# Layer-1 attention: tensor-engine start-up wait on the DMAs that set constant rows and clear scratch memory

A Trainium2 kernel in raw Bass, reviewed for correctness before it was run.

## The reference

~~~python
import numpy as np
import jax
import jax.numpy as jnp
def _softmax(x, axis=-1):
    return jax.nn.softmax(x, axis=axis)
def _gelu(x):
    return jax.nn.gelu(x, approximate=True)
def _silu(x):
    return jax.nn.silu(x)
def _sigmoid(x):
    return jax.nn.sigmoid(x)
def _layernorm(x, axis=-1, eps=1e-05):
    m = jnp.mean(x, axis=axis, keepdims=True)
    v = jnp.var(x, axis=axis, keepdims=True)
    return (x - m) / jnp.sqrt(v + eps)
def _scatter_add(tgt, idx, src, axis=0):
    return tgt.at[idx].add(src)
def _segment_sum(src, seg, n):
    return jax.ops.segment_sum(src, seg, n)
kernel_name = 'mk_adaln_d2_jaxref_r8_c3ef0d'
def setup_inputs(seed: int=0):
    np.random.seed(seed)
    _w = jnp.asarray
    def _L0_attn_setup():
        import jax, jax.numpy as jnp
        import numpy as np
        D = 128
        key = jax.random.key(seed)
        ks = jax.random.split(key, 5)
        x = jax.random.normal(ks[0], (4, 256, D), dtype=jnp.float32)
        Wqkv = jax.random.normal(ks[1], (D, 3 * D), dtype=jnp.float32) * D ** (-0.5)
        bqkv = jnp.zeros((3 * D,), dtype=jnp.float32)
        Wout = jax.random.normal(ks[2], (D, D), dtype=jnp.float32) * D ** (-0.5)
        bout = jnp.zeros((D,), dtype=jnp.float32)
        return {'x': x, 'Wqkv': Wqkv, 'bqkv': bqkv, 'Wout': Wout, 'bout': bout}
    _L0_attn_in = _L0_attn_setup()
    def _L0_ffn_setup():
        import jax, jax.numpy as jnp
        import numpy as np
        BLOCK = 16
        _GRID = jnp.array([0.0, 0.5, 1.0, 1.5, 2.0, 3.0, 4.0, 6.0], dtype=jnp.float32)
        _MID = jnp.array([0.25, 0.75, 1.25, 1.75, 2.5, 3.5, 5.0], dtype=jnp.float32)
        def fp4_quant_dequant(x):
            shape = x.shape
            xb = x.reshape(shape[:-1] + (shape[-1] // BLOCK, BLOCK))
            scale = jnp.max(jnp.abs(xb), axis=-1, keepdims=True) / 6.0
            scale = jnp.maximum(scale, jnp.float32(1e-12))
            xn = xb / scale
            idx = jnp.searchsorted(_MID, jnp.abs(xn))
            q = _GRID[idx] * jnp.sign(xn) * scale
            return q.reshape(shape)
        def fp4_linear(x, w):
            xq = fp4_quant_dequant(x)
            wq = fp4_quant_dequant(w)
            return jnp.einsum('bsk,nk->bsn', xq, wq)
        key = jax.random.key(seed)
        k1, k2, k3, k4 = jax.random.split(key, 4)
        H, I = (128, 352)
        x = jax.random.normal(k1, (4, 512, H), dtype=jnp.float32)
        w_gate = jax.random.normal(k2, (I, H), dtype=jnp.float32) * 0.02
        w_up = jax.random.normal(k3, (I, H), dtype=jnp.float32) * 0.02
        w_down = jax.random.normal(k4, (H, I), dtype=jnp.float32) * 0.02
        return {'x': x, 'w_gate': w_gate, 'w_up': w_up, 'w_down': w_down}
    _L0_ffn_in = _L0_ffn_setup()
    _L0_c = _w((lambda *s: np.random.randn(*s).astype(np.float32) * 0.05)(8, 128))
    _L0_wmod = _w((lambda *s: np.random.randn(*s).astype(np.float32) * 0.05)(128, 6 * 128) * 128 ** (-0.5))
    def _L1_attn_setup():
        import jax, jax.numpy as jnp
        import numpy as np
        _J6 = jnp.array([[0, 0, 0, 0, 0, 1], [0, 0, 0, 0, -1, 0], [0, 0, 0, 1, 0, 0], [0, 0, 1, 0, 0, 0], [0, -1, 0, 0, 0, 0], [1, 0, 0, 0, 0, 0]], dtype=jnp.float32)
        _PI = jnp.array([0, 0, 0, 1, 1, 2])
        _PJ = jnp.array([1, 2, 3, 2, 3, 3])
        def exterior(p1, p2):
            L = p1[..., _PI] * p2[..., _PJ] - p1[..., _PJ] * p2[..., _PI]
            n = jnp.clip(jnp.linalg.norm(L, axis=-1, keepdims=True), 1e-12)
            return L / n
        key = jax.random.key(seed)
        ks = jax.random.split(key, 8)
        B, T, D, H = (2, 256, 128, 16)
        pd = 4
        s = 0.02
        return {'x': jax.random.normal(ks[0], (B, T, D), jnp.float32), 'w_qkv': jax.random.normal(ks[1], (3 * D, D), jnp.float32) * s, 'b_qkv': jnp.zeros((3 * D,), jnp.float32), 'w1_write': jax.random.normal(ks[2], (pd * H, D), jnp.float32) * s, 'w2_write': jax.random.normal(ks[3], (pd * H, D), jnp.float32) * s, 'w1_read': jax.random.normal(ks[4], (pd * H, D), jnp.float32) * s, 'w2_read': jax.random.normal(ks[5], (pd * H, D), jnp.float32) * s, 'w_out': jax.random.normal(ks[6], (D, D), jnp.float32) * s, 'b_out': jnp.zeros((D,), jnp.float32), 'decay_logits': jnp.full((H,), 4.6, jnp.float32), 'bias_scale': jnp.full((H,), 0.1, jnp.float32)}
    _L1_attn_in = _L1_attn_setup()
    def _L1_ffn_setup():
        import jax, jax.numpy as jnp
        import numpy as np
        D_IN, D_HID = (128, 512)
        def _ternary(key, shape):
            return jax.random.randint(key, shape, -1, 2).astype(jnp.float32)
        def _tlin(x, w, s):
            return jnp.einsum('bsi,oi->bso', x, w) * s
        key = jax.random.key(seed)
        ks = jax.random.split(key, 12)
        inv = lambda fan: 1.0 / np.sqrt(fan).astype(np.float32)
        return {'x': jax.random.normal(ks[0], (4, 256, D_IN), dtype=jnp.float32), 'w1_w': _ternary(ks[1], (D_HID, D_IN)), 'w1_s': jax.random.uniform(ks[2], (D_HID,), dtype=jnp.float32) * inv(D_IN), 'w2_w': _ternary(ks[3], (D_HID, D_IN)), 'w2_s': jax.random.uniform(ks[4], (D_HID,), dtype=jnp.float32) * inv(D_IN), 'h1_w': _ternary(ks[5], (D_HID, D_HID)), 'h1_s': jax.random.uniform(ks[6], (D_HID,), dtype=jnp.float32) * inv(D_HID), 'h2_w': _ternary(ks[7], (D_HID, D_HID)), 'h2_s': jax.random.uniform(ks[8], (D_HID,), dtype=jnp.float32) * inv(D_HID), 'w3_w': _ternary(ks[9], (D_IN, D_HID)), 'w3_s': jax.random.uniform(ks[10], (D_IN,), dtype=jnp.float32) * inv(D_HID)}
    _L1_ffn_in = _L1_ffn_setup()
    _L1_c = _w((lambda *s: np.random.randn(*s).astype(np.float32) * 0.05)(8, 128))
    _L1_wmod = _w((lambda *s: np.random.randn(*s).astype(np.float32) * 0.05)(128, 6 * 128) * 128 ** (-0.5))
    _d = {'L0_attn_x': _L0_attn_in['x'], 'L0_attn_Wqkv': _L0_attn_in['Wqkv'], 'L0_attn_bqkv': _L0_attn_in['bqkv'], 'L0_attn_Wout': _L0_attn_in['Wout'], 'L0_attn_bout': _L0_attn_in['bout'], 'L0_ffn_w_gate': _L0_ffn_in['w_gate'], 'L0_ffn_w_up': _L0_ffn_in['w_up'], 'L0_ffn_w_down': _L0_ffn_in['w_down'], 'L0_c': _L0_c, 'L0_wmod': _L0_wmod, 'L1_attn_w_qkv': _L1_attn_in['w_qkv'], 'L1_attn_b_qkv': _L1_attn_in['b_qkv'], 'L1_attn_w1_write': _L1_attn_in['w1_write'], 'L1_attn_w2_write': _L1_attn_in['w2_write'], 'L1_attn_w1_read': _L1_attn_in['w1_read'], 'L1_attn_w2_read': _L1_attn_in['w2_read'], 'L1_attn_w_out': _L1_attn_in['w_out'], 'L1_attn_b_out': _L1_attn_in['b_out'], 'L1_attn_decay_logits': _L1_attn_in['decay_logits'], 'L1_attn_bias_scale': _L1_attn_in['bias_scale'], 'L1_ffn_w1_w': _L1_ffn_in['w1_w'], 'L1_ffn_w1_s': _L1_ffn_in['w1_s'], 'L1_ffn_w2_w': _L1_ffn_in['w2_w'], 'L1_ffn_w2_s': _L1_ffn_in['w2_s'], 'L1_ffn_h1_w': _L1_ffn_in['h1_w'], 'L1_ffn_h1_s': _L1_ffn_in['h1_s'], 'L1_ffn_h2_w': _L1_ffn_in['h2_w'], 'L1_ffn_h2_s': _L1_ffn_in['h2_s'], 'L1_ffn_w3_w': _L1_ffn_in['w3_w'], 'L1_ffn_w3_s': _L1_ffn_in['w3_s'], 'L1_c': _L1_c, 'L1_wmod': _L1_wmod}
    _x0 = _d['L0_attn_x']
    _d['L0_attn_x'] = jax.random.normal(jax.random.fold_in(jax.random.key(seed), 1), (8, 512, 128), dtype=_x0.dtype)
    del _x0
    return _d
def reference(L0_attn_x, L0_attn_Wqkv, L0_attn_bqkv, L0_attn_Wout, L0_attn_bout, L0_ffn_w_gate, L0_ffn_w_up, L0_ffn_w_down, L0_c, L0_wmod, L1_attn_w_qkv, L1_attn_b_qkv, L1_attn_w1_write, L1_attn_w2_write, L1_attn_w1_read, L1_attn_w2_read, L1_attn_w_out, L1_attn_b_out, L1_attn_decay_logits, L1_attn_bias_scale, L1_ffn_w1_w, L1_ffn_w1_s, L1_ffn_w2_w, L1_ffn_w2_s, L1_ffn_h1_w, L1_ffn_h1_s, L1_ffn_h2_w, L1_ffn_h2_s, L1_ffn_w3_w, L1_ffn_w3_s, L1_c, L1_wmod):
    def _L0_attn_ref(x, Wqkv, bqkv, Wout, bout):
        import jax, jax.numpy as jnp
        import numpy as np
        D = 128
        d = x.shape[-1]
        scale = d ** (-0.5)
        qkv = x @ Wqkv + bqkv
        q, k, v = jnp.split(qkv, 3, axis=-1)
        attn = jnp.einsum('bsd,btd->bst', q, k) * scale
        attn = jax.nn.softmax(attn, axis=-1)
        out = jnp.einsum('bst,btd->bsd', attn, v)
        return out @ Wout + bout
    def _L0_ffn_ref(x, w_gate, w_up, w_down):
        import jax, jax.numpy as jnp
        import numpy as np
        BLOCK = 16
        _GRID = jnp.array([0.0, 0.5, 1.0, 1.5, 2.0, 3.0, 4.0, 6.0], dtype=jnp.float32)
        _MID = jnp.array([0.25, 0.75, 1.25, 1.75, 2.5, 3.5, 5.0], dtype=jnp.float32)
        def fp4_quant_dequant(x):
            shape = x.shape
            xb = x.reshape(shape[:-1] + (shape[-1] // BLOCK, BLOCK))
            scale = jnp.max(jnp.abs(xb), axis=-1, keepdims=True) / 6.0
            scale = jnp.maximum(scale, jnp.float32(1e-12))
            xn = xb / scale
            idx = jnp.searchsorted(_MID, jnp.abs(xn))
            q = _GRID[idx] * jnp.sign(xn) * scale
            return q.reshape(shape)
        def fp4_linear(x, w):
            xq = fp4_quant_dequant(x)
            wq = fp4_quant_dequant(w)
            return jnp.einsum('bsk,nk->bsn', xq, wq)
        gate = fp4_linear(x, w_gate)
        y = fp4_linear(x, w_up)
        h = jax.nn.silu(gate) * y
        return fp4_linear(h, w_down)
    def _L1_attn_ref(x, w_qkv, b_qkv, w1_write, w2_write, w1_read, w2_read, w_out, b_out, decay_logits, bias_scale):
        import jax, jax.numpy as jnp
        import numpy as np
        _J6 = jnp.array([[0, 0, 0, 0, 0, 1], [0, 0, 0, 0, -1, 0], [0, 0, 0, 1, 0, 0], [0, 0, 1, 0, 0, 0], [0, -1, 0, 0, 0, 0], [1, 0, 0, 0, 0, 0]], dtype=jnp.float32)
        _PI = jnp.array([0, 0, 0, 1, 1, 2])
        _PJ = jnp.array([1, 2, 3, 2, 3, 3])
        def exterior(p1, p2):
            L = p1[..., _PI] * p2[..., _PJ] - p1[..., _PJ] * p2[..., _PI]
            n = jnp.clip(jnp.linalg.norm(L, axis=-1, keepdims=True), 1e-12)
            return L / n
        B, T, D = x.shape
        H = decay_logits.shape[0]
        dh = D // H
        pd = w1_write.shape[0] // H
        scale = dh ** (-0.5)
        qkv = (x @ w_qkv.T + b_qkv).reshape(B, T, 3, H, dh)
        qkv = jnp.transpose(qkv, (2, 0, 3, 1, 4))
        q, k, v = (qkv[0], qkv[1], qkv[2])
        std_logits = jnp.einsum('bhqd,bhkd->bhqk', q, k) * scale
        x_prev = jnp.concatenate([jnp.zeros((B, 1, D), x.dtype), x[:, :-1]], axis=1)
        w1 = (x_prev @ w1_write.T).reshape(B, T, H, pd)
        w2 = (x @ w2_write.T).reshape(B, T, H, pd)
        write_lines = exterior(w1, w2)
        r1 = (x @ w1_read.T).reshape(B, T, H, pd)
        r2 = (x @ w2_read.T).reshape(B, T, H, pd)
        read_lines = exterior(r1, r2)
        J_write = jnp.einsum('bthi,ij->bthj', write_lines, _J6)
        incidence = jnp.einsum('bqhp,bkhp->bhqk', read_lines, J_write)
        decays = jax.nn.sigmoid(decay_logits)
        pos = jnp.arange(T, dtype=x.dtype)
        diffs = pos[:, None] - pos[None, :]
        past = diffs > 0
        diffs_pos = jnp.where(past, diffs, 0.0)
        weights = decays[:, None, None] ** diffs_pos[None] * past[None].astype(x.dtype)
        bias = incidence * weights[None] * bias_scale[None, :, None, None]
        logits = std_logits + bias
        causal_mask = diffs < 0
        logits = jnp.where(causal_mask[None, None], -jnp.inf, logits)
        attn = jax.nn.softmax(logits, axis=-1)
        out = jnp.einsum('bhqk,bhkd->bqhd', attn, v).reshape(B, T, D)
        return out @ w_out.T + b_out
    def _L1_ffn_ref(x, w1_w, w1_s, w2_w, w2_s, h1_w, h1_s, h2_w, h2_s, w3_w, w3_s):
        import jax, jax.numpy as jnp
        import numpy as np
        D_IN, D_HID = (128, 512)
        def _ternary(key, shape):
            return jax.random.randint(key, shape, -1, 2).astype(jnp.float32)
        def _tlin(x, w, s):
            return jnp.einsum('bsi,oi->bso', x, w) * s
        h = jax.nn.silu(_tlin(x, w1_w, w1_s)) * _tlin(x, w2_w, w2_s)
        h = jax.nn.gelu(_tlin(h, h1_w, h1_s), approximate=False)
        h = jax.nn.gelu(_tlin(h, h2_w, h2_s), approximate=False)
        return _tlin(h, w3_w, w3_s)
    x = L0_attn_x
    mod = (_silu(L0_c) @ L0_wmod).reshape(L0_c.shape[0], 6, 1, -1)
    sa, ca, ga, sb, cb, gb = (mod[:, 0], mod[:, 1], mod[:, 2], mod[:, 3], mod[:, 4], mod[:, 5])
    ga = (2 * (ga >= 0) - 1) * jnp.maximum(jnp.abs(ga), 0.25)
    gb = (2 * (gb >= 0) - 1) * jnp.maximum(jnp.abs(gb), 0.25)
    h = _layernorm(x, axis=-1) * (1 + ca) + sa
    x = x + ga * _L0_attn_ref(h, L0_attn_Wqkv, L0_attn_bqkv, L0_attn_Wout, L0_attn_bout)
    h = _layernorm(x, axis=-1) * (1 + cb) + sb
    x = x + gb * _L0_ffn_ref(h, L0_ffn_w_gate, L0_ffn_w_up, L0_ffn_w_down)
    mod = (_silu(L1_c) @ L1_wmod).reshape(L1_c.shape[0], 6, 1, -1)
    sa, ca, ga, sb, cb, gb = (mod[:, 0], mod[:, 1], mod[:, 2], mod[:, 3], mod[:, 4], mod[:, 5])
    ga = (2 * (ga >= 0) - 1) * jnp.maximum(jnp.abs(ga), 0.25)
    gb = (2 * (gb >= 0) - 1) * jnp.maximum(jnp.abs(gb), 0.25)
    h = _layernorm(x, axis=-1) * (1 + ca) + sa
    x = x + ga * _L1_attn_ref(h, L1_attn_w_qkv, L1_attn_b_qkv, L1_attn_w1_write, L1_attn_w2_write, L1_attn_w1_read, L1_attn_w2_read, L1_attn_w_out, L1_attn_b_out, L1_attn_decay_logits, L1_attn_bias_scale)
    h = _layernorm(x, axis=-1) * (1 + cb) + sb
    x = x + gb * _L1_ffn_ref(h, L1_ffn_w1_w, L1_ffn_w1_s, L1_ffn_w2_w, L1_ffn_w2_s, L1_ffn_h1_w, L1_ffn_h1_s, L1_ffn_h2_w, L1_ffn_h2_s, L1_ffn_w3_w, L1_ffn_w3_s)
    return x
_drawn_inputs = setup_inputs
def setup_inputs(seed=0):
    import zlib
    import numpy as np
    out = dict(_drawn_inputs(seed))
    spreads = {'L0_attn_bqkv': (0.0, 0.1),
     'L0_attn_bout': (0.0, 0.1),
     'L1_attn_b_qkv': (0.0, 0.1),
     'L1_attn_b_out': (0.0, 0.1),
     'L1_attn_decay_logits': (4.599999904632568, 0.2),
     'L1_attn_bias_scale': (0.10000000149011612, 0.2)}
    factors = {}
    for name, (base, spread) in spreads.items():
        noise = np.random.default_rng([zlib.crc32(name.encode()), seed]).standard_normal(out[name].shape)
        drawn = base * np.exp(spread * noise) if base else spread * noise
        out[name] = jnp.asarray(drawn.astype(out[name].dtype))
    for name, factor in factors.items():
        out[name] = (out[name] * factor).astype(out[name].dtype)
    return out
~~~

## The kernel before

This version failed with a semaphore race:

~~~text
SemaphoreRace: PE (I-3656) waits for semaphore $184 3_ones >= 320, which can be met by SP (I-3087) (incremented it to 16), SP (I-3088) (incremented it to 32), SP (I-3089) (incremented it to 48), SP (I-3090) (incremented it to 64), SP (I-3091) (incremented it to 80), SP (I-3092) (incremented it to 96), SP (I-3093) (incremented it to 112), SP (I-3094) (incremented it to 128), SP (I-3095) (incremented it to 144), SP (I-3096) (incremented it to 160), SP (I-3097) (incremented it to 176), SP (I-3098) (incremented it to 192), SP (I-3099) (incremented it to 208), SP (I-3100) (incremented it to 224), SP (I-3101) (incremented it to 240), SP (I-3102) (incremented it to 256), SP (I-3103) (incremented it to 272), SP (I-3104) (incremented it to 288), SP (I-3105) (incremented it to 304), SP (I-3106) (incremented it to 320) and also by SP (I-3091) (incremented it to 80), SP (I-3092) (incremented it to 96), SP (I-3093) (incremented it to 112), SP (I-3094) (incremented it to 128), SP (I-3095) (incremented it to 144), SP (I-3096) (incremented it to 160), SP (I-3097) (incremented it to 176), SP (I-3098) (incremented it to 192), SP (I-3099) (incremented it to 208), SP (I-3100) (incremented it to 224), SP (I-3101) (incremented it to 240), SP (I-3102) (incremented it to 256), SP (I-3103) (incremented i [cut]
~~~

Parts that the change does not touch are left out, as marked.

~~~python
from contextlib import ExitStack
import concourse.bass as bass
import numpy as np
from concourse import mybir
F32 = mybir.dt.float32
F16 = mybir.dt.float16
BF16 = mybir.dt.bfloat16
I32 = mybir.dt.int32
ACT = mybir.ActivationFunctionType
ALU = mybir.AluOpType
AX = mybir.AxisListType
P = 128
B, T, D = 8, 512, 128
NT = T // P
FF = 352
HID = 512
NO = HID // P
H, DH = 16, 8
NL = 6
EPS = 1e-5
FP4_MAX = 6.0
BELOW_ONE = 1.0 - 2.0 ** -24
ROUND_HALF = 1.5 * 2.0 ** 22
GROUPS = (("ga0", "bg0", "cb0", "sb0"), ("gb0",), ("ga1", "bg1", "gb1"))
# ... lines 25 to 33 left out
class Chip:
    def __init__(self, nc, ctx):
        self.nc, self.ctx = nc, ctx
        self.pe, self.dve, self.act, self.pool, self.sp = nc.tensor, nc.vector, nc.scalar, nc.gpsimd, nc.sync
        self.psum = ctx.enter_context(nc.psum_tensor("bank", [P, 8 * 512], F32))[:, :]
        self.bank = [self.banks(i, 1) for i in range(8)]
        self.s_gate, self.gates = ctx.enter_context(nc.semaphore("s_gate")), 0
    def sb(self, name, cols, dt=F32, rows=P, at=None):
        return (at or self.ctx).enter_context(self.nc.sbuf_tensor(name, [rows, cols], dt))[:, :]
    def banks(self, i, n):
        return self.psum[:, i * 512:(i + n) * 512]
    def signals(self, stage, names, at=None):
        return [(at or self.ctx).enter_context(self.nc.semaphore(f"{stage}_{n}")) for n in names.split()]
# ... lines 47 to 240 left out
def attention0(c, t, sh):
    pe, dve, act, pool, sp, bank = c.pe, c.dve, c.act, c.pool, c.sp, c.bank
    own = ExitStack()
    with own:
        sb = lambda *a, **k: c.sb(*a, at=own, **k)
        SCALE = float(D) ** -0.5
        TOTAL = B * NT
# ... lines 248 to 255 left out
        E_ = [sb(f"E{i}", T) for i in range(3)]
        PT = [sb(f"PT{i}", NT * T) for i in range(2)]
# ... lines 258 to 494 left out
def ffn0(c, t, sh):
    pe, dve, act, pool, sp, bank = c.pe, c.dve, c.act, c.pool, c.sp, c.bank
    own = ExitStack()
    with own:
        sb = lambda *a, **k: c.sb(*a, at=own, **k)
        FP = 3 * P
        HALVES = 2 * B
# ... lines 502 to 513 left out
        PIECES = (0, P, FF - P)
# ... lines 515 to 747 left out
def attention1(c, t, sh):
    nc, pe, dve, act, pool, sp, bank = c.nc, c.pe, c.dve, c.act, c.pool, c.sp, c.bank
    own = ExitStack()
    with own:
        sb = lambda *a, **k: c.sb(*a, at=own, **k)
        SCALE = float(DH) ** -0.5
        NR, KX = NL * H, T * (NT - 1) // 2
        VH = DH + 1
        NP4 = 4 * 4 * H
        HEADS, G, RING, LAG, NV = B * H, 4, 4, 8, 3
        GROUPS_ = HEADS // G
        LAST = HEADS + LAG + 4 * G
        R_NEAR = 3 * NL
        R_STD, R_DEC, R_LINES = R_NEAR + 3 * DH, R_NEAR + 3 * DH + 3 * NL, R_NEAR + 3 * DH + 6 * NL
        R_MAX = R_LINES + 3
        HB = P // 2
        PAIRS = [(k, a) for k in range(NT) for a in range(k + 1, NT)]
        BY_ROW = [(0, 2), (1, 2), (0, 3), (1, 3), (0, 1), (2, 3)]
        NP = len(PAIRS)
        SEG = NT + NP
        MAX_UNIT = 2.0 ** 15
        off = [P * a * (a - 1) // 2 for a in range(NT + 1)]
        s_w, s_wb, s_edge = c.signals("3", "w wb edge")
        s_iota, s_sig, s_clamp, s_ln, s_dk, s_dec, s_zero, s_ones, s_W, s_Wm, s_past = c.signals("3", "iota sig clamp ln dk dec zero ones W Wm past")
        s_arg, s_half, s_mask = c.signals("3", "arg half mask")
        s_stats, s_aggr, s_ve, s_rstd, s_shift, s_xh = c.signals("3", "stats aggr ve rstd shift xh")
# ... lines 774 to 783 left out
        scr = {n: nc.dram_tensor(f"scr_{n}", [2, r, H, w], F16, kind="Internal").ap()
# ... lines 785 to 798 left out
        W, WT = sb("W", H * HB), sb("WT", H * HB)
        maskq, maskk = sb("maskq", P, dt=BF16), sb("maskk", HB, dt=BF16)
        Dq, Dk = sb("Dq", P, rows=NR), sb("Dk", KX // 2, rows=NR)
        QO = [sb(f"QO{i}", G * T, dt=F16) for i in range(RING)]
        KB = [sb(f"KB{i}", G * T, dt=F16) for i in range(RING)]
        KC = [sb(f"KC{i}", G * T, dt=F16) for i in range(RING)]
        KA = [sb(f"KA{i}", G * KX, dt=F16) for i in range(RING)]
        ET = [sb(f"ET{i}", SEG * P) for i in range(8)]
        NE = len(ET)
# ... lines 808 to 817 left out
        Y = oT
# ... lines 819 to 827 left out
        HALVES = (slice(0, HB), slice(HB, P))
        def place(n):
            return n // G % RING, n % G
        def group_at(n, after):
            q, r = divmod(n - after - G - LAG, G)
            return q if r == 0 and 0 <= q < GROUPS_ else None
        AHEAD = 11
# ... lines 835 to 847 left out
        def on_sp():
# ... lines 849 to 854 left out
            def keep_std(b):
                p = b % 2
                sp.wait_ge(s_std, 2 * b + 2)
                if b >= 2:
                    for i in range(RING):
                        sp.wait_ge(s_fetch[i], 64 * (b - 1))
                s4 = rows_of(std, 4)
# ... lines 862 to 879 left out
            def fetch(g):
                i, b = g % RING, g // RING
                if g % RING == 0:
                    sp.wait_ge(s_wstd, 160 * (b + 1))
                    sp.wait_ge(s_wline, 224 * (b + 1))
                if g >= RING:
                    sp.wait_ge(s_ownT, G * (g - RING + 1))
                    sp.wait_ge(s_offT, G * (g - RING + 1))
                for dst, r0, n, k0, k1 in ((QO, 0, "q", 0, R_MAX), (KC, R_DEC, "k", R_STD, R_DEC), (KB, 0, "k", 0, R_STD), (KA, R_NEAR, "a", 0, R_DEC - R_NEAR)):
                    sp.dma_start(dst[i][r0:r0 + k1 - k0, :].rearrange("p (h t) -> p h t", h=G), scr[n][b % 2][k0:k1, G * i:G * (i + 1), :]).then_inc(s_fetch[i], 16)
            def set_maxima(g):
                sp.wait_ge(s_mrow, g + 1)
                sp.dma_start(QO[g % RING][R_LINES:R_MAX, :], mrow[g % 2]).then_inc(s_mset[g % 2], 16)
            sp.wait_ge(s_zero, 1 + 4 * RING)
            for i in range(RING):
                sp.dma_start(KB[i][R_LINES:R_MAX, :], units).then_inc(s_ones, 16)
                for x in range(2):
                    sp.dma_start(KA[i][R_LINES:R_MAX, x * G * KX // 2:(x + 1) * G * KX // 2], units[:, 0:G * KX // 2]).then_inc(s_ones, 16)
                for p in range(2):
                    sp.dma_start(scr["q"][p][R_LINES:R_MAX, G * i:G * (i + 1), :], KC[0][0:3, :].rearrange("p (h t) -> p h t", h=G)).then_inc(s_ones, 16)
            for n in ("q", "k"):
                for p in range(2):
                    sp.dma_start(scr[n][p][0:R_NEAR].rearrange("r (g h) t -> (r g) (h t)", g=H // G), KC[0][0:R_NEAR * H // G, :]).then_inc(s_ones, 16)
            sp.wait_ge(s_ones, 5 * RING * 16 + 64)
            keep_std(0)
            keep_lines(0)
# ... lines 906 to 908 left out
            for g in range(GROUPS_):
                b, x = divmod(g, RING)
                if x == 2 and b + 1 < B:
                    keep_lines(b + 1)
# ... lines 913 to 1006 left out
            yield
            act.wait_ge(s_xT, b + 1)
            if b:
                act.wait_ge(s_line, 2 * b)
            act.activation(hT[:, 1:T + 1], psA, ACT.Identity, bias=sh.chan["sa1"][:, b:b + 1], scale=sh.chan["ca1"][:, b:b + 1]).then_inc(s_hT, 1)
            yield
            for j in range(2):
                act.wait_ge(s_qkmm, 2 * b + j + 1)
                if j == 0 and b:
                    act.wait_ge(s_L, b)
                act.activation(x32[j], psA, ACT.Identity, bias=bqk[:, j:j + 1], scale=SCALE if j == 0 else 1.0).then_inc(s_x32, 1)
                yield
            act.wait_ge(s_vmm, b + 1)
            if b >= NV:
                act.wait_ge(s_pv, 4 * (b - NV + 1))
            act.activation(vv[b % NV][:, 0:NT * H * VH].rearrange("p (i h e) -> p i h e", i=NT, h=H)[:, :, :, 0:DH],
                           psA.rearrange("p (i h e) -> p i h e", i=NT, h=H), ACT.Copy).then_inc(s_vv, 1)
            yield
            for s in range(2):
                act.wait_ge(s_line, 2 * b + s + 1)
                if s == 0 and b:
                    act.wait_ge(s_mult, 2 * b)
                    act.wait_ge(s_dlo, 2 * b)
                act.activation(part(cp, s), psA, ACT.Copy).then_inc(s_cp, 1)
                yield
            yield from blank(6)
            for j in range(2):
                act.wait_ge(s_LT, 2 * b + j + 1)
                if j == 0 and b:
                    act.wait_ge(s_wline, 224 * b)
                act.activation(part(raw, 2 - 2 * j), psA[0:NR, :], ACT.Copy).then_inc(s_raw, 1)
                yield
                act.wait_ge(s_dec32, 2 * b + j + 1)
                act.activation(part(dk, 0, KX) if j == 0 else part(dq, 0), dk32 if j == 0 else dq32, ACT.Copy)
                act.activation(part(dkn if j == 0 else dqn, 0, T // 2), dkn32 if j == 0 else dqn32, ACT.Copy).then_inc(s_d16, 1)
                yield
        def operands_pool(b):
            yield from blank(2)
            pool.wait_ge(s_ve, b + 1)
            if b:
                pool.wait_ge(s_xh, b)
            pool.tensor_tensor(sh.rstd, sh.ve, sh.neghalf[:, 0:NT], ALU.pow).then_inc(s_rstd, 1)
            pool.wait_ge(s_rstd, b + 1)
            pool.tensor_tensor(shift, nmean, sh.rstd, ALU.mult).then_inc(s_shift, 1)
            yield from blank(3)
            for j in range(2):
                pool.wait_ge(s_x32, 2 * b + j + 1)
                if j == 0 and b:
                    pool.wait_ge(s_wstd, 160 * b)
                pool.tensor_copy(part(std, 2 * j), x32[j]).then_inc(s_hi, 1)
                pool.wait_ge(s_hi, 2 * b + j + 1)
                pool.tensor_tensor(part(std, 2 * j + 1), x32[j], part(std, 2 * j), ALU.subtract).then_inc(s_std, 1)
                yield
            yield from blank(2)
            points = cp.rearrange("p (t f c h) -> p t f c h", t=NT, f=4, c=4)
            Mv = M.rearrange("p (s w i h) -> p s w i h", s=8, w=2, i=NL)
            Lv = L.rearrange("p (s i h) -> p s i h", s=8, i=NL)
            pool.wait_ge(s_cp, 2 * b + 2)
            pool.wait_ge(s_std, 2 * b + 2)
            for j in range(2):
                p1, p2 = points[:, :, 2 * j], points[:, :, 2 * j + 1]
                for x, i0 in ((0, 0), (1, 3), (2, 5)):
                    n = 3 - x
                    one = lambda q: q[:, :, x:x + 1, :].to_broadcast([P, NT, n, H])
                    to = Mv[:, NT * j:NT * (j + 1), :, i0:i0 + n, :]
                    pool.tensor_tensor(to[:, :, 0], p2[:, :, x + 1:4, :], one(p1), ALU.mult)
                    g_ = pool.tensor_tensor(to[:, :, 1], p1[:, :, x + 1:4, :], one(p2), ALU.mult)
                g_.then_inc(s_mult, 1)
                yield
            w, r = slice(0, NT), slice(NT, 2 * NT)
            pool.wait_ge(s_mult, 2 * b + 2)
            if b:
                pool.wait_ge(s_LT, 2 * b)
            pool.tensor_tensor(Lv[:, w], Mv[:, w, 0], Mv[:, w, 1], ALU.subtract)
            pool.tensor_tensor(Lv[:, r, 0:6:5], Mv[:, r, 1, 0:6:5], Mv[:, r, 0, 0:6:5], ALU.subtract)
            pool.tensor_tensor(Lv[:, r, 1:5:3], Mv[:, r, 0, 1:5:3], Mv[:, r, 1, 1:5:3], ALU.subtract)
            pool.tensor_tensor(Lv[:, r, 2], Mv[:, r, 1, 3], Mv[:, r, 0, 3], ALU.subtract)
            pool.tensor_tensor(Lv[:, r, 3], Mv[:, r, 1, 2], Mv[:, r, 0, 2], ALU.subtract).then_inc(s_L, 1)
            pool.wait_ge(s_L, b + 1)
            if b:
                pool.wait_ge(s_d16, 2 * b)
            pool.tensor_tensor(sq, L, L, ALU.mult).then_inc(s_sq, 1)
            yield
            pool.wait_ge(s_rn, b + 1)
            for i in range(3):
                for k, (x_, y_) in enumerate(((rn, rn), (nh, n2))):
                    pool.tensor_tensor(nh, x_, y_, ALU.mult).then_inc(s_newton, 1)
                    pool.wait_ge(s_newton, 12 * b + 4 * i + k + 1)
                pool.tensor_scalar(nh, nh, -0.5, 1.5, ALU.mult, ALU.add).then_inc(s_newton, 1)
                pool.wait_ge(s_newton, 12 * b + 4 * i + 3)
                pool.tensor_tensor(rn, rn, nh, ALU.mult).then_inc(s_newton, 1)
                pool.wait_ge(s_newton, 12 * b + 4 * i + 4)
                if i < 2:
                    yield
            pool.tensor_tensor(Lv, Lv, rn.rearrange("p (s o h) -> p s o h", s=8, o=1).to_broadcast([P, 8, NL, H]), ALU.mult).then_inc(s_Ln, 1)
            yield from blank(3)
            for j in range(2):
                width, x32_, x16, near32, near = (KX, dk32, dk, dkn32, dkn) if j == 0 else (T, dq32, dq, dqn32, dqn)
                pool.wait_ge(s_d16, 2 * b + j + 1)
                pool.tensor_tensor(part(x16, 1, width), x32_, part(x16, 0, width), ALU.subtract)
                pool.tensor_tensor(part(near, 1, T // 2), near32, part(near, 0, T // 2), ALU.subtract).then_inc(s_dlo, 1)
                yield from blank(2)
        def on_pe():
            def block(x, n, a):
                i, h = place(n)
                return x[i][:, h * T + a * P:h * T + (a + 1) * P]
            def decayed(n, k, a):
                i, h = place(n)
                at = h * KX + off[a] + k * P
                return KA[i][:, at:at + P]
            def incidences(n):
                if n % G == 0:
                    pe.wait_ge(s_fetch[n // G % RING], 64 * (n // H + 1))
                if n:
                    pe.wait_ge(s_ra, n)
                for a in range(NT):
                    for z in HALVES:
                        m = pe.matmul(psD[z, a * P + HB:(a + 1) * P], block(QO, n, a)[:, z], block(KC, n, a)[:, z], start=a == 0, stop=False, skip_group_check=True)
                m.then_inc(s_inc, 1)
            def on_diagonal(n):
                pe.wait_ge(s_wq, n + 1)
                for a in range(NT):
                    q, k = block(QO, n, a), block(KB, n, a)
                    pe.matmul(psD[HB:P, a * P:(a + 1) * P], q[:, HB:P], k, start=False, stop=False, skip_group_check=True)
                    pe.matmul(psD[0:HB, a * P + HB:(a + 1) * P], q[:, 0:HB], k[:, 0:HB], start=False, stop=False, skip_group_check=True)
                pe.matmul(tiles(psD), sh.identh, over(maskq, NT), start=False, stop=True, skip_group_check=True).then_inc(s_own, 1)
            def below(n):
                if n:
                    pe.wait_ge(s_rc, n)
                for x, (k, a) in enumerate(BY_ROW):
                    m = pe.matmul(psX[:, x * P:(x + 1) * P], block(QO, n, a), decayed(n, k, a), start=True, stop=True, skip_group_check=True)
                m.then_inc(s_off, 1)
            def incidences_by_key(n):
                if n:
                    pe.wait_ge(s_expd, n)
                for a in range(NT):
                    for z in HALVES:
                        m = pe.matmul(psDT[z, a * P:a * P + HB], block(KC, n, a)[:, z], block(QO, n, a)[:, z], start=a == 0, stop=False, skip_group_check=True)
                m.then_inc(s_incT, 1)
            def on_diagonal_by_key(n):
                pe.wait_ge(s_wk, n + 1)
                for a in range(NT):
                    q, k = block(QO, n, a), block(KB, n, a)
                    pe.matmul(psDT[0:HB, a * P:(a + 1) * P], k[:, 0:HB], q, start=False, stop=False, skip_group_check=True)
                    pe.matmul(psDT[HB:P, a * P:a * P + HB], k[:, HB:P], q[:, HB:P], start=False, stop=False, skip_group_check=True)
                pe.matmul(half(psDT, 0), sh.identh, over(maskk, NT), start=False, stop=True, skip_group_check=True).then_inc(s_ownT, 1)
            def below_by_key(n):
                if n % G == 0:
                    pe.wait_ge(s_mset[n // G % 2], 16 * (n // G // 2 + 1))
                if n:
                    pe.wait_ge(s_expo, n)
                for x, (k, a) in enumerate(PAIRS):
                    m = pe.matmul(psXT[:, x * P:(x + 1) * P], decayed(n, k, a), block(QO, n, a), start=True, stop=True, skip_group_check=True)
                m.then_inc(s_offT, 1)
            def turn_maxima(g):
                pe.wait_ge(s_split, 5 * (g + 1))
                if g:
                    pe.wait_ge(s_mrow, g)
                pe.matmul(psM, m16[g % 2], ident16, start=True, stop=True).then_inc(s_mT, 1)
            def values(q, k):
                b = q // 4
                if k == 0:
                    pe.wait_ge(s_expd, G * (q + 1))
                    pe.wait_ge(s_expo, G * (q + 1))
                    if q:
                        pe.wait_ge(s_O, q)
                at, first = k * P, NT + sum(NT - 1 - x for x in range(k))
                for c0, c1, e0 in ((at, at + P, at), (at + P, T, first * P)):
                    if c0 < c1:
                        for n in range(G * q, G * q + G):
                            h = n % H
                            r, v0 = 32 * (h % 4), (k * H + h) * VH
                            m = pe.matmul(psO[r:r + 32, c0:c1], vv[b % NV][:, v0:v0 + 32], ET[n % NE][:, e0:e0 + c1 - c0],
                                          start=c0 == 0, stop=k == NT - 1, skip_group_check=True)
                if k == NT - 1:
                    m.then_inc(s_pv, 1)
            def turn_out(q):
                pe.wait_ge(s_oS, q + 1)
                for i in range(NT):
                    m = pe.transpose(psO[:, i * P:(i + 1) * P], oS[:, i * P:(i + 1) * P], sh.ident)
                m.then_inc(s_oT, 1)
            def turn_rows(b):
                pe.wait_ge(s_O, 4 * b + 4)
                if b + 3 < B:
                    pe.wait_ge(s_cp, 2 * (b + 3) + 2)
                else:
                    pe.wait_ge(s_rawlo, 2 * B)
                if b:
                    pe.wait_ge(s_Y, b)
                for i in range(NT):
                    m = pe.transpose(psA[:, i * P:(i + 1) * P], O[:, i * P:(i + 1) * P], sh.ident)
                m.then_inc(s_OT, 1)
            def project(b):
                pe.wait_ge(s_rows, b + 1)
                for i in range(NT):
                    m = pe.matmul(psA[:, i * D:(i + 1) * D], oT[:, i * P:(i + 1) * P], wo, start=True, stop=True)
                m.then_inc(s_proj, 1)
            pe.wait_ge(s_w, 48)
            pe.wait_ge(s_wb, 80)
            step(operands_pe(0), 30)
            pe.wait_ge(s_ones, 5 * RING * 16)
            pe.wait_ge(s_edge, 1)
            pe.wait_ge(s_mask, 1)
            side = sides(operands_pe)
            incidences(0)
            for n in range(LAST):
                j = n - LAG
                if n < HEADS:
                    on_diagonal(n)
                q = group_at(n, 1)
                if q is not None:
                    values(q, 0)
                q = group_at(n, 2)
                if q is not None:
                    values(q, 1)
                q = group_at(n, 3)
                if q is not None:
                    values(q, 2)
                    values(q, 3)
                q = group_at(n, 4)
                if q is not None:
                    turn_out(q)
                b = rows_at(n, 0)
                if b is not None:
                    turn_rows(b)
                b = rows_at(n, 1)
                if b is not None:
                    project(b)
                side(n)
                if 0 <= j < HEADS:
                    incidences_by_key(j)
                if n < HEADS:
                    below(n)
                if n + 1 < HEADS:
                    incidences(n + 1)
                if 0 <= j < HEADS:
                    on_diagonal_by_key(j)
                if 0 <= j + 1 < HEADS:
                    below_by_key(j + 1)
                g, x = divmod(n - 5, G)
                if x == 0 and 0 <= g < GROUPS_:
                    turn_maxima(g)
        def on_dve():
            def weigh(n):
                h = n % H
                dve.wait_ge(s_inc, n + 1)
                dve.tensor_tensor(half(psD, 1), half(psD, 1), over(W[:, h * HB:(h + 1) * HB], NT), ALU.mult).then_inc(s_wq, 1)
            def weigh_by_key(n):
                h = n % H
                dve.wait_ge(s_incT, n + 1)
                dve.tensor_tensor(half(psDT, 0), half(psDT, 0), over(WT[:, h * HB:(h + 1) * HB], NT), ALU.mult).then_inc(s_wk, 1)
            def largest_on_diagonal(n):
                g, x = divmod(n, G)
                dve.wait_ge(s_own, n + 1)
                dve.tensor_reduce(tiles(mo[g % 2][:, x * NT * NT:(x + 1) * NT * NT])[:, :, 0], tiles(psD), AX.X, ALU.max).then_inc(s_ra, 1)
            def largest_below(n):
                g, x = divmod(n, G)
                to = tiles(mo[g % 2][:, x * NT * NT:(x + 1) * NT * NT])
                dve.wait_ge(s_off, n + 1)
                dve.tensor_reduce(to[:, 2:4, 1:3], psX[:, 0:T].rearrange("p (a k c) -> p a k c", a=2, k=2), AX.X, ALU.max).then_inc(s_rb, 1)
                dve.tensor_reduce(mo[g % 2][:, x * NT * NT + 5:x * NT * NT + 16:10], tiles(psX[:, T:NP * P], 2), AX.X, ALU.max).then_inc(s_rc, 1)
                if x == G - 1:
                    dve.wait_ge(s_rc, n + 1)
                    if g >= 2:
                        dve.wait_ge(s_split, 5 * (g - 1))
                    dve.tensor_reduce(mx[g % 2], tiles(mo[g % 2], G * NT), AX.X, ALU.max).then_inc(s_mx, 1)
            def normalise(q):
                g4 = q % 4
                pv = psO.rearrange("p (i j e) -> p i j e", i=NT, j=4)
                rv = rs.rearrange("p (i j o) -> p i j o", i=NT, j=4)
                dve.wait_ge(s_oT, q + 1)
                dve.reciprocal(rv, pv[:, :, :, DH:DH + 1]).then_inc(s_rcp, 1)
                dve.wait_ge(s_rcp, q + 1)
                if g4 == 0 and q:
                    dve.wait_ge(s_OT, q // 4)
                dve.tensor_tensor(O.rearrange("p (i j e) -> p i j e", i=NT, j=H)[:, :, 4 * g4:4 * g4 + 4, :],
                                  pv[:, :, :, 0:DH], rv.to_broadcast([P, NT, 4, DH]), ALU.mult).then_inc(s_O, 1)
            def residual(b):
                dve.wait_ge(s_proj, b + 1)
                if b:
                    dve.wait_ge(s_add, b)
                dve.tensor_tensor(tiles(Y), tiles(psA), over(sh.row("ga1", b), NT), ALU.mult).then_inc(s_Y, 1)
            dve.memset(units, MAX_UNIT).then_inc(s_zero, 1)
            for i in range(RING):
                for x in (QO, KB, KC, KA):
                    dve.memset(x[i].bitcast(I32), 0).then_inc(s_zero, 1)
            dve.wait_ge(s_sig, 1)
            dve.wait_ge(s_iota, 1)
            for x in (lg, lgc):
                dve.tensor_scalar(x, x, 2.0 ** -60, None, ALU.max)
            for x, to in zip(D0, D0h):
                for z in HALVES:
                    v = dve.tensor_scalar(to[z, :], x[z, z], 0.0, None, ALU.max)
            v.then_inc(s_clamp, 1)
            dve.memset(hT[:, 0:1], 0.0)
            dve.wait_ge(s_w, 48)
            dve.tensor_scalar(bqk[:, 0:1], bqk[:, 0:1], SCALE, None, ALU.mult)
            dve.tensor_copy(ident16, sh.ident)
            for x in mo:
                dve.memset(x, -3e38)
            for x in vv:
                dve.memset(x, 1.0)
            for x in ET:
                v = dve.memset(half(x[HB:P, 0:T], 0), 0.0)
            v.then_inc(s_edge, 1)
            dve.wait_ge(s_ln, 1)
            dve.wait_ge(s_clamp, 1)
            for w, d in zip((W, WT), D0h):
                dve.tensor_tensor(tiles(w, H), over(d, H), each(lg, HB), ALU.mult).then_inc(s_arg, 1)
            dve.wait_ge(s_edge, 1)
            side = operands_dve(0)
            step(side, 2)
            dve.wait_ge(s_dk, 1)
            dve.tensor_scalar(Dq, Dq, bsc, None, ALU.mult).then_inc(s_dec, 1)
            dve.wait_ge(s_past, 3)
            for x in HALVES:
                for y, to in zip(past, pasth):
                    v = dve.tensor_copy(to[x, :], y[x, x])
            v.then_inc(s_half, 1)
            dve.memset(maskq[0:HB, 0:HB], -1e30)
            dve.memset(maskq[HB:P, 0:HB], 0.0)
            for x in HALVES:
                dve.tensor_copy(maskq[x, HB:P], sh.maskh[x, x])
                v = dve.tensor_copy(maskk[x, :], cut[x, x])
            v.then_inc(s_mask, 1)
            dve.wait_ge(s_half, 1)
            for i, w in enumerate((W, WT)):
                dve.wait_ge(s_W, i + 1)
                dve.tensor_tensor(tiles(w, H), tiles(w, H), each(bs, HB), ALU.mult).then_inc(s_Wm, 1)
                dve.wait_ge(s_Wm, 2 * i + 1)
                dve.tensor_tensor(tiles(w, H), tiles(w, H), over(pasth[i], H), ALU.mult).then_inc(s_Wm, 1)
            dve.wait_ge(s_dec, 1)
            step(side, 30)
            dve.wait_ge(s_Wm, 4)
            side = sides(operands_dve)
            for n in range(LAST):
                j = n - LAG
                if n < HEADS:
                    weigh(n)
                if 0 < n <= HEADS:
                    largest_below(n - 1)
                if n < HEADS:
                    largest_on_diagonal(n)
                if 0 <= j < HEADS:
                    weigh_by_key(j)
                q = group_at(n, 5)
                if q is not None:
                    normalise(q)
                b = rows_at(n, 2)
                if b is not None:
                    residual(b)
                side(n)
        def on_act():
            def below(n):
                act.wait_ge(s_offT, n + 1)
                if n >= NE:
                    act.wait_ge(s_pv, (n - NE) // G + 1)
                act.activation(ET[n % NE][:, T:SEG * P], psXT[:, 0:NP * P], ACT.Exp).then_inc(s_expo, 1)
            def on_diagonal(n):
                act.wait_ge(s_ownT, n + 1)
                to = ET[n % NE][:, 0:T]
                act.activation(to[0:HB, :], psDT[0:HB, :], ACT.Exp)
                act.activation(half(to[HB:P, :], 1), half(psDT[HB:P, :], 0), ACT.Exp).then_inc(s_expd, 1)
            def keep_maxima(g):
                act.wait_ge(s_mT, g + 1)
                if g >= 2:
                    act.wait_ge(s_mset[g % 2], 16 * (g // 2))
                act.activation(mrow[g % 2], psM, ACT.Copy).then_inc(s_mrow, 1)
            def gather(q):
                act.wait_ge(s_pv, q + 1)
                if q:
                    act.wait_ge(s_oT, q)
                act.activation(oS, psO, ACT.Copy).then_inc(s_oS, 1)
            def keep_rows(b):
                act.wait_ge(s_OT, b + 1)
                if b:
                    act.wait_ge(s_add, b)
                act.activation(oT, psA, ACT.Copy).then_inc(s_rows, 1)
            act.wait_ge(s_wb, 80)
            act.activation(lg, lg, ACT.Sigmoid)
            act.activation(lgc, lgc, ACT.Sigmoid).then_inc(s_sig, 1)
            act.wait_ge(s_clamp, 1)
            act.activation(lg, lg, ACT.Ln)
            act.activation(lgc, lgc, ACT.Ln).then_inc(s_ln, 1)
            act.wait_ge(s_ln, 1)
            act.activation(Dq, Dq, ACT.Exp, scale=lgc)
            act.activation(Dk, Dk, ACT.Exp, scale=lgc).then_inc(s_dk, 1)
            for i, w in enumerate((W, WT)):
                act.wait_ge(s_arg, i + 1)
                act.activation(w, w, ACT.Exp).then_inc(s_W, 1)
            act.wait_ge(s_edge, 1)
            step(operands_act(0), 30)
            side = sides(operands_act)
            for n in range(LAST):
                j = n - LAG
                side(n)
                q = group_at(n, 4)
                if q is not None:
                    gather(q)
                b = rows_at(n, 1)
                if b is not None:
# ... lines 1408 to 1466 left out
def ffn1(c, t, sh, out):
    pe, dve, act, pool, sp, bank = c.pe, c.dve, c.act, c.pool, c.sp, c.bank
    own = ExitStack()
    with own:
# ... lines 1471 to 1487 left out
        Y = sb("4Y", T)
# ... lines 1489 to 1493 left out
        NW = len(pieces)
# ... lines 1495 to 1713 left out
_OUT = (B, T, D)
def kernel(**inputs):
# ... lines 1716 to 1723 left out
    arrays = {
# ... lines 1725 to 1735 left out
        "lgc": np.tile(g["L1_attn_decay_logits"], NL).reshape(-1, 1), "bsc": np.tile(g["L1_attn_bias_scale"], NL).reshape(-1, 1),
# ... lines 1737 to 1740 left out
    t = {k[3:]: nc.dram_tensor(k, v.shape, mybir.dt.from_np(v.dtype), kind="ExternalInput").ap() for k, v in arrays.items()}
    out = nc.dram_tensor("out", _OUT, F32, kind="ExternalOutput").ap()
# ... lines 1743 to 1746 left out
~~~

## The change

Before the head loop of `attention1`, SP fills the constant rows of `KB` and `KA`, clears the maxima rows of the query scratch, and clears the near-diagonal rows of the query and key scratch. All of these DMAs count on `s_ones`. The tensor engine now waits for the full count, the same value that SP waits for, so that exactly one set of increments can satisfy its wait. The head loop then computes row maxima, exponentials by key and the weighted values, software-pipelined over PE, DVE, ACT, Pool and SP.

~~~diff
--- before.py
+++ after.py
@@ -1203,9 +1203,9 @@
                 m.then_inc(s_proj, 1)
             pe.wait_ge(s_w, 48)
             pe.wait_ge(s_wb, 80)
             step(operands_pe(0), 30)
-            pe.wait_ge(s_ones, 5 * RING * 16)
+            pe.wait_ge(s_ones, 5 * RING * 16 + 64)
             pe.wait_ge(s_edge, 1)
             pe.wait_ge(s_mask, 1)
             side = sides(operands_pe)
             incidences(0)
~~~

## The check

The check is the build for the chip, then a run in the instruction-level simulator with its race detector on. The run must end, and the outputs must be finite and agree with the reference within bounds. The ways it can end:

A. it passes
B. a data race: two accesses to the same memory (SBUF, PSUM or DRAM) that nothing orders, a PSUM bank conflict among them
C. a semaphore race: a wait that different increments can meet, or an increment or clear that is not ordered with a wait and can change what the wait sees
D. deadlock or hang: instructions wait on each other for ever, whether the build finds the cycle, the simulator stops, or the run times out
E. NaN or inf turns up in an output or on the way
F. wrong values: finite, but they differ from the reference by more than the check allows
G. a read of memory that was never written or still holds another tile's data, or an access out of bounds
H. the build refuses the kernel: no space, an operand or instruction that the hardware rules do not allow, or a check of the builder such as low-precision accumulation
I. the chip stops the program with an error

## The review, before the run

**The changed wait.** Each of the four trips over `RING` issues one `KB` DMA, two `KA` DMAs and two scratch DMAs, which makes 20. The loop over `("q", "k")` and two parities adds 4. That is 24 × 16 = 384 = `5 * RING * 16 + 64`. PE and SP now both wait for the final total, so no subset of increments can meet either wait. These DMAs depend only on `s_zero >= 17`, and DVE gives 1 + 16 = 17 as its first work. The new wait cannot block. The reported race is closed.

**Checked and found safe**
- Scratch clearing: `[18,16,512]` viewed as 72 × 2048 matches `KC[0][0:72, :]`. SP's own wait for 384 orders it before `keep_lines` and before `fetch` overwrites `KC[0]`.
- Row maps: QO 0:81, KB 0:42 and 78:81, KC 60:78, KA 18:60 and 78:81. The rest stays zero from the memsets.
- `psD` written-bits: `start=a == 0` per half clears the quadrants. Columns 0:HB are then overwritten and HB:P accumulate, and the mask matmul fills the untouched corner. In `psDT` the unwritten corner is never read.
- Fetch reuse: `s_ownT` and `s_offT` reach `G * (g - RING + 1)` before a ring slot is overwritten.
- `s_mset` parity counts agree on PE and ACT. `s_split` (5 per group), `s_Wm` (4) and `s_newton` (12 per batch) also agree.
- `ET` reuse: `below(n)` waits for `s_pv` of the group eight heads back, and PE issues those values earlier.
- Numerics: the coarse f16 split of the maxima cancels between softmax numerator and denominator.

**The place that deserves the least trust: program order around `psO`.** It is used in turn by `values(q)`, `gather(q)`, `turn_out(q)` and `normalise(q)`. The guard in `values` is `if q: pe.wait_ge(s_O, q)`, so group q may start only after `normalise(q-1)`.

With G = 4 and LAG = 8, `group_at(n, 1)` gives n = 4q + 13 for `values(q, 0)`. `group_at(n, 5)` gives n = 4(q−1) + 17 = 4q + 13 for `normalise(q-1)`. Both fall in the same loop trip. The first case is n = 17, with q = 1 on PE and q = 0 on DVE.

PE at n = 17 issues `on_diagonal(17)`, then `values(1, 0)`, which waits for `s_O >= 1`. Only after that come `side(17)` and `incidences_by_key(9)`, which would raise `s_incT` to 10.

DVE at n = 17 issues `weigh(17)`, `largest_below(16)`, `largest_on_diagonal(17)`, then `weigh_by_key(9)`. Only after that comes `normalise(0)`, the first increment of `s_O`.
- The first three can be met: `s_inc` 18 and `s_off` 17 come from PE trip 16, and `s_own` 18 comes from the start of PE trip 17.
- `weigh_by_key(9)` waits for `s_incT >= 10`. PE has issued `incidences_by_key` only for 0 to 8, one increment each, so the value is 9.

PE therefore waits for `normalise(0)`, which sits behind `weigh_by_key(9)` in DVE's queue. DVE waits for `incidences_by_key(9)`, which sits behind `values(1, 0)` in PE's queue. Both queues issue in order, and in the code shown only `normalise` raises `s_O` and only `incidences_by_key` raises `s_incT`. No other engine can break the cycle. The earlier version stopped at PE's start-up wait, before the head loop, so its report does not clear this point.

**Not visible:** `keep_lines`, the DVE and PE operand generators, and where `psM` lies. A race there before trip 17 could be reported first.

Chances: A 0.08, B 0.07, C 0.06, D 0.73, E 0.01, F 0.03, G 0.01, H 0.005, I 0.005.

Forecast: D

## The result

The version deadlocked.

~~~text
DeadlockException: Deadlock detected!
simulate(): machine quiescent with 54 timeline(s) still parked — deadlock:
  core 0 I-12270: parked on SemWait { wait: SyncWait { sync_type: semaphore, id: 239, ant_name: Some("3_incT"), wait_mode: sem_ge_imm, wait_value: Some(10), wait_reg: None }, receive_overhead_ns: 7 }
  core 0 I-12272: parked on DeviceAcquire { device: Engine { engine: DVE, component: WAIT_STAGE }, role: OTHER, parts: DeviceParts { mask: 65535, mode: 0 } }
  core 0 I-12274: parked on DeviceAcquire { device: Engine { engine: DVE, component: WAIT_STAGE }, role: OTHER, parts: DeviceParts { mask: 65535, mode: 0 } }
  core 0 I-12276: parked on DeviceAcquire { device: Engine { engine: DVE, component: WAIT_STAGE }, role: OTHER, parts: DeviceParts { mask: 65535, mode: 0 } }
  core 0 I-12278: parked on DeviceAcquire { device: Engine { engine: DVE, component: WAIT_STAGE }, role: OTHER, parts: DeviceParts { mask: 65535, mode: 0 } }
  core 0 I-12279: parked on DeviceAcquire { device: Engine { engine: DVE, component: WAIT_STAGE }, role: OTHER, parts: DeviceParts { mask: 65535, mode: 0 } }
  core 0 I-12281: parked on DeviceAcquire { device: Engine { engine: DVE, component: WAIT_STAGE }, role: OTHER, parts: DeviceParts { mask: 65535, mode: 0 } }
  core 0 I-12283: parked on DeviceAcquire { device: Engine { engine: DVE, component: WAIT_STAGE }, role: OTHER, parts: DeviceParts { mask: 65535, mode: 0 } }
  core 0 I-12285: parked on DeviceAcquire { device: Engine { engine: DVE, component: WAIT_STAGE }, role: OTHER, parts: DeviceParts { mask: 65535, mode: 0 } }
  core 0 I-12292: parked on DeviceAcquire { device: Engine { engine: DVE, component: ISSUE_QUEUE }, role: OTHER, parts: DeviceParts { mask: 65535, mode: 0 } }
  core 0 I-13838: parked on SemWait { wait: SyncWait { sync_type: semaphore, id: 241, ant_name: Some("3_ownT"), wait_mode: sem_ge_imm, wait_value: Some(10), wait_reg: None }, receive_overhead_ns: 8 }
  core 0 I-13839: parked on DeviceAcquire { device: Engine { engine: Activation, component: WAIT_STAGE }, role: OTHER, parts: DeviceParts { mask: 65535, mode: 0 } }
  core 0 I-13841: parked on DeviceAcquire { device: Engine { engine: Activation, component: WAIT_STAGE }, role: OTHER, parts: DeviceParts { mask: 65535, mode: 0 } }
  core 0 I-15193: parked on SemWait { wait: SyncWait { sync_type: semaphore, id: 233, ant_name: Some("3_mx"), wait_mode: sem_ge_imm, wait_value: Some(5), wait_reg: None }, receive_overhead_ns: 8 }
  core 0 I-3220: parked on SemWait { wait: SyncWait { sync_type
~~~

## The repair

A later version passed the same check. Against the failing version:

~~~diff
--- before.py
+++ after.py
@@ -1337,27 +1337,27 @@
                 dve.tensor_tensor(tiles(w, H), tiles(w, H), over(pasth[i], H), ALU.mult).then_inc(s_Wm, 1)
             dve.wait_ge(s_dec, 1)
             step(side, 30)
             dve.wait_ge(s_Wm, 4)
             side = sides(operands_dve)
             for n in range(LAST):
                 j = n - LAG
                 if n < HEADS:
                     weigh(n)
+                q = group_at(n, 5)
+                if q is not None:
+                    normalise(q)
                 if 0 < n <= HEADS:
                     largest_below(n - 1)
                 if n < HEADS:
                     largest_on_diagonal(n)
                 if 0 <= j < HEADS:
                     weigh_by_key(j)
-                q = group_at(n, 5)
-                if q is not None:
-                    normalise(q)
                 b = rows_at(n, 2)
                 if b is not None:
                     residual(b)
                 side(n)
         def on_act():
             def below(n):
                 act.wait_ge(s_offT, n + 1)
                 if n >= NE:
                     act.wait_ge(s_pv, (n - NE) // G + 1)
~~~

## Which parts matter

Each of these was run through the same check:

- only the part of the repair at lines 1346 to 1346 (from `if 0 < n <= HEADS:`) of the failing version: failed with a data race ("RaceCondition: Single-core race (core 0) / READ(rs) without proper synchronization with prior op WRITE(rs) which is DVE instruction #822, but this READ is only synchronized with DVE instructions through #817. / Prior Instruction I-12276 : DVE Reciprocal wait:S[3_oT]>=1 out=[dt.float32@rs_set:[[16, 128], [1, 16]]] in=[dt.float32@bank_set+3080:[[4096, 128], [32, 16]]]  update:S[3_rcp]++1")
- only the part of the repair at lines 1352 to 1354 (from `q = group_at(n, 5)`) of the failing version: deadlocked, as before

## Why

**The cycle.** PE and DVE each wait in loop trip 17 for something that stands later in the other's program.

With `G` = 4 and `LAG` = 8, `group_at(n, a)` returns q when n = 4q + 12 + a.
- On PE, `values(q, 0)` is called at n = 4q + 13 through `group_at(n, 1)`.
- On DVE, `normalise(q)` is called at n = 4q + 17 through `group_at(n, 5)`. `normalise(q-1)` therefore also falls at n = 4q + 13.

`values` takes `pe.wait_ge(s_O, q)` only `if q`, so q = 1 at n = 17 is the first trip in which it waits for `s_O`.

PE's order in trip 17 is `on_diagonal(17)`, `values(1, 0)`, `side(17)`, `incidences_by_key(9)`. `values(1, 0)` needs `s_O >= 1`. `incidences_by_key(9)` stands after it and would raise `s_incT` to 10.

DVE's order in the same trip is `weigh(17)`, `largest_below(16)`, `largest_on_diagonal(17)`, `weigh_by_key(9)`, `normalise(0)`. `weigh_by_key(9)` waits for `s_incT` to reach 10. `normalise(0)` stands after it and gives the first increment of `s_O`. Each engine issues in order, so neither moves.

**The message.** The first parked line is a wait on `3_incT` for the value 10, which is `weigh_by_key(9)`. The DVE entries behind it are held at its wait stage and issue queue.

The wait on `3_ownT` for 10 is ACT's `on_diagonal(9)`. Its producer, `on_diagonal_by_key(9)`, stands later still in PE's trip 17. The wait on `3_mx` for 5 needs `largest_below(19)`, which DVE calls in trip 20. No line in the printed part of the dump names PE, so PE's side is read from the code.

**The change under review.** `pe.wait_ge(s_ones, 5 * RING * 16 + 64)` is not part of the cycle. The version before it was stopped at PE's start-up wait, ahead of the head loop, so the deadlock had not been reached.

**The repair.** It moves the call of `normalise(q)` to just after `weigh(n)`. By then `s_oT >= 1` can be met: `turn_out(0)` is in PE's trip 16, before the `incidences(17)` that `weigh(17)` waits for. `normalise(0)` raises `s_O`, PE passes `values(1, 0)` and reaches `incidences_by_key(9)`, and `weigh_by_key(9)` follows. This breaks the cycle itself. The `psO` guard stays as it was.

**The two halves.** The inserted call breaks the cycle; the deletion keeps `normalise` to one call per group.

With the insertion alone, `normalise(0)` runs twice in trip 17. The second call's `dve.wait_ge(s_rcp, q + 1)` asks for 1, which the first call's reciprocal already gave. The second multiply can then read `rs` before the second reciprocal has written it.

The race text fits this. Counting back from the second reciprocal, #822, come `weigh_by_key(9)` (#821), `largest_on_diagonal(17)` (#820), the two reductions of `largest_below(16)` (#819, #818) and the first call's multiply (#817). That multiply is what `s_O` reports to PE. DVE had also passed `weigh_by_key(9)` in that run, so the deadlock was gone.

With the deletion alone, `normalise` is never called, nothing raises `s_O`, and the kernel deadlocks as before.

**Not settled.** By reading, any place before `weigh_by_key` in the trip would break this cycle, for example just after `largest_on_diagonal` (not run).

## On a chip

Yes, by reading: both engines would wait for ever and the execute would end in a timeout. The Trainium skill's TensorE page says that only weight loads are pulled ahead while matmuls stay in program order, and that VectorE's queue is strictly first-in, first-out, so no reordering breaks the cycle. No chip run is shown.

## The review in hindsight

The review named the cause and chose the right letter. The deciding step was to turn the two `group_at` calls into trip numbers and see that "Both fall in the same loop trip", and then to write out each engine's order inside trip 17. It counted `s_incT` at 9 against a wait for 10, which is the value in the tool's first parked line.

It also checked that DVE's three earlier calls could be met, so the stop was placed at `weigh_by_key(9)` and not before. It did not take the earlier version's race report as clearance for the head loop, since that version had stopped at PE's start-up wait. No flaw bears on the result.

## What to carry to other kernels

When one engine's wait is fed by another engine in the same loop trip, write both engines' calls for that trip in code order, with the semaphore values, and look for a pair in which each producer stands behind the other's wait. Begin with the first trip in which a conditional guard such as `if q:` becomes active. A fix that clears a start-up failure may let the code behind it run for the first time, so the main loop needs a full review then. When a call is moved, insertion and deletion belong together: a second copy of the call can find its semaphore wait already met by the first.
